# Block stack: attention, MLP, recurrent mixing, state-space scan and routed experts

A Trainium2 kernel in raw Bass, and a series of changes to it. Each change is traced through the code, then its result is given.

The kernel takes each sequence in two groups of 512 rows through the stages "head", "attention", "mlp", "rwkv", "middle", "scan" and "back", and then sends each batch entry through a routed expert. `schedule` merges the steps of all groups into one `order`, and every engine has a generator per stage that issues its own instructions step by step. Matmul results, transposes and scan decays live in eight PSUM banks, which `schedule` hands out from a first-in first-out list `idle`. Per bank, `filled` and `drained` count the tenants: `free` waits for the earlier tenants to be emptied, `full` for the bank to be written and `gone` for it to be read out. Buffers in SBUF and DRAM are ordered by further semaphores such as `hidden`, `aT_ready` and `values_done`, whose targets `Sem.at` computes from the group index.

## The inputs

The reference program's inputs, by name, type and shape:

~~~text
L0_attn_x: float32 [8, 1024, 256]
L0_attn_w_qkv: float32 [768, 256]
L0_attn_w_o: float32 [256, 256]
L0_attn_ln1_g: float32 [256]
L0_attn_ln1_b: float32 [256]
L0_attn_ln2_g: float32 [256]
L0_attn_ln2_b: float32 [256]
L0_attn_mlp_w1: float32 [1024, 256]
L0_attn_mlp_b1: float32 [1024]
L0_attn_mlp_w2: float32 [256, 1024]
L0_attn_mlp_b2: float32 [256]
L0_ffn_W_r: float32 [256, 256]
L0_ffn_W_k: float32 [256, 256]
L0_ffn_W_v: float32 [256, 256]
L0_ffn_mu_r: float32 [256]
L0_ffn_mu_k: float32 [256]
L1_attn_in_proj_w: float32 [1024, 256]
L1_attn_conv_w: float32 [512, 1, 4]
L1_attn_x_proj_w: float32 [96, 512]
L1_attn_dt_proj_w: float32 [512, 64]
L1_attn_dt_proj_b: float32 [512]
L1_attn_A_log: float32 [512, 16]
L1_attn_D: float32 [512]
L1_attn_out_proj_w: float32 [256, 512]
L1_ffn_Wr: float32 [256, 8]
L1_ffn_br: float32 [8]
L1_ffn_W1: float32 [8, 256, 1024]
L1_ffn_b1: float32 [8, 1024]
L1_ffn_W2: float32 [8, 1024, 256]
L1_ffn_b2: float32 [8, 256]
~~~

## The kernel

This version passes the check below. Parts that the changes do not touch are left out, as marked.

~~~python
from contextlib import ExitStack
import concourse.bass as bass
from concourse import mybir
ALU = mybir.AluOpType
ACT = mybir.ActivationFunctionType
AX = mybir.AxisListType
F32 = mybir.dt.float32
BF16 = mybir.dt.bfloat16
U32 = mybir.dt.uint32
P = 128
CREDIT = 4
class Sem:
    def __init__(self, nc, ctx, name, per=1, step=1):
        self.sem = ctx.enter_context(nc.semaphore(name))
        self.per, self.step = per, step
    def at(self, i, k=1):
        return self.sem, (CREDIT + i * self.per + k) * self.step
ATT0, PROBS, TURNED, QUAD = 14, 3, 4, 4
AFTER = ATT0 + 72
TILES, QUADS = 64, 16
SCAN0, INPUT_AT, DECAY_AT, OUT_AT, SUM_AT, GATE_AT = 10, -6, -2, 6, 11, 14
GATE_LOAD_AT = 20
B_LOAD_AT, U_LOAD_AT, C_LOAD_AT = -17, -11, -5
SCAN_STEPS = SCAN0 + 8 * (QUADS - 1) + GATE_AT + 1
SCAN_PERIOD = 136
COSTS = {
    "head": [2.45] * 6,
    "attention": [1.81] * 2 + [0.8] * (ATT0 - 2 + 18) + [1] * 54 + [1.5] + [1.57] * 4,
    "mlp": [1.5] * 2 + [1] * 8 + [1.31] * 8 + [4] + [1.04] * 8 + [2.5] * 3,
    "rwkv": [1.5] * 5 + [1] * 11 + [1.6] + [2.5] * 3,
    "middle": [1.68] * 2 + [1] * 8 + [1.15] * 8 + [1] * 11,
    "scan": [1] * SCAN_STEPS,
    "back": [2.26] + [1] * 4 + [2.06] * 3 + [1] * 2,
    "route": [1] * 3,
    "fetch": [1],
    "expert": [1] * 12 + [0.95] * 13,
}
THREADS = (
    (("head", "attention"), 0, 0.0, 1.0),
    (("mlp", "rwkv", "middle"), 1, 0.0, 1.0),
    (("scan",), 2, 0.041, 0.041 + SCAN_STEPS / SCAN_PERIOD),
    (("back",), 3, 0.16, 0.35),
    (("route",), 3, 0.407, 0.437),
    (("fetch",), 4, 0.437, 0.447),
    (("expert",), 4, 0.467, 0.979),
)
VECTOR_QUADS = 14 * ((5, 13),) + ((1, 4, 7, 10, 13), tuple(range(1, QUADS, 2)))
def uses_of(stage, quads=()):
    if stage == "attention":
        out = [("t1.0", 0, 1), ("t1.1", 0, 1), ("q0", 2, 3), ("q1", 4, 5), ("k0", 6, 7), ("k1", 8, 9),
               ("v0", 10, 11), ("v1", 12, 13)]
        for n in range(32):
            v, odd = divmod(n, 2)
            at = ATT0 + 4 * v
            out += [(f"s{n}", ATT0 + 8 * (n // 4), at + 1 + odd), (f"p{n}", at + 5 + odd, at + 6 + 2 * odd)]
            if n % 4 == 0:
                out.append((f"a{n // 4}", ATT0 + 2 * n + 13, ATT0 + 2 * n + 14))
        return out + [("o0", AFTER, AFTER + 1), ("o1", AFTER, AFTER + 1)]
    if stage == "mlp":
        return ([("t2.0", 0, 1), ("t2.1", 0, 1)] + [(f"h{m}", 2 + 2 * m, 3 + 2 * m) for m in range(8)]
                + [(f"m{t}", 19 + 2 * t, 20 + 2 * t) for t in range(4)])
    if stage == "rwkv":
        return [("t3.0", 0, 2), ("t3.1", 0, 3), ("rk0", 4, 6), ("rk1", 6, 8), ("rr0", 8, 9), ("rr1", 10, 11),
                ("rv0", 12, 13), ("rv1", 14, 15)]
    if stage == "middle":
        return ([("t4.0", 0, 1), ("t4.1", 0, 1)] + [(f"x{m}", 2 + 2 * m, 4 + 2 * m) for m in range(4)]
                + [(f"z{m}", 10 + 2 * m, 12 + 2 * m) for m in range(4)] + [("low", 15, 16)]
                + [(f"dt{m}", 18 + 2 * m, 22 + 2 * m) for m in range(4)])
    if stage == "scan":
        return ([(f"d{k}", SCAN0 + 2 * k + DECAY_AT, SCAN0 + 2 * k + (1 if k // 4 in quads else 0))
                 for k in range(TILES)]
                + [(f"y{m}", SCAN0 + 32 * m + SUM_AT, SCAN0 + 8 * (4 * m + 3) + GATE_AT) for m in range(4)])
    if stage == "back":
        return [("w0", 1, 2), ("w1", 3, 4), ("t5.0", 8, 9), ("t5.1", 8, 9)]
    if stage == "route":
        return [("pick", 1, 2)]
    if stage == "expert":
        return [(f"e{half}.{m}", 12 * half + 2 * m, 12 * half + 2 * m + 1) for half in range(2) for m in range(6)]
    return []
class Use:
    def __init__(self, bank, n, f):
        self.bank, self.n, self.f = bank, n, f
def schedule(batches):
# ... lines 84 to 93 left out
                    chain.append((i + lag + begin + (end - begin) * spent / total, thread, stage, which, step))
                    spent += cost
            if chain:
                chains[thread, i] = chain
    begins, ends = {}, {}
    for stage in COSTS:
        for quads in (set(VECTOR_QUADS) if stage == "scan" else {()}):
            for name, first, last in uses_of(stage, quads):
                begins.setdefault((stage, quads, first), []).append(name)
                ends.setdefault((stage, quads, last), []).append(name)
    order, uses = [], {}
    idle, counted, signalled = list(range(8)), [0] * 8, [0] * 8
    while chains:
        for key, chain in sorted(chains.items(), key=lambda c: c[1][0][:2]):
            _, _, stage, i, step = chain[0]
            quads = VECTOR_QUADS[i] if stage == "scan" else ()
            names = begins.get((stage, quads, step), ())
            thread, group = key
            waits = THREADS[thread][0] != ("scan",) and (thread, group - 1) in chains
            if len(names) <= len(idle) and not waits:
                break
        else:
            raise AssertionError("no bank is idle")
        order.append((stage, i, step))
        for name in names:
            bank = idle.pop(0)
            uses[stage, i, name] = Use(bank, counted[bank], signalled[bank])
            counted[bank] += 1
            signalled[bank] += not (stage == "scan" and name[0] == "y")
        for name in ends.get((stage, quads, step), ()):
            idle.append(uses[stage, i, name].bank)
        del chain[0]
        if not chain:
            del chains[key]
    return order, uses
def build_block_stack(nc, d):
    BATCH, SEQ, D = d["x"].shape
    KD = D // P
    GT = 4
    G = GT * P
    GROUPS = SEQ // G
    HEADS, HD = 16, 16
    WINDOW = 128
    FF = d["mlp_w1T"].shape[1]
    KF = FF // P
    ED = d["out_wT"].shape[0]
    KE = ED // P
    NS = d["A_log"].shape[1]
    RANK = d["dt_wT"].shape[0]
    TAPS = d["conv_w"].shape[1]
    EXPERTS, _, MFF = d["W1"].shape
    KM = MFF // P
    EPS = 1e-5
    MASKED = -1e30
    QSCALE = float(HD) ** -0.5
    PAIRS = HEADS // 2
    NQ = 4
    EL = P // NQ
    assert WINDOW == P and SEQ % G == 0 and HD == 16 and GROUPS == 2 and KE * 16 == TILES and NS == 4 * NQ and EL * NQ == P
    order, uses = schedule(BATCH)
    with ExitStack() as ctx:
        def sb(name, shape, dt=F32):
            return ctx.enter_context(nc.sbuf_tensor(name, shape, dt))
        banks = [ctx.enter_context(nc.psum_tensor(f"bank{i}", [P, 512], F32)) for i in range(8)]
        filled = [ctx.enter_context(nc.semaphore(f"filled{i}")) for i in range(8)]
        drained = [ctx.enter_context(nc.semaphore(f"drained{i}")) for i in range(8)]
        def free(u):
            return drained[u.bank], CREDIT + u.n
        def full(u):
            return filled[u.bank], CREDIT + u.f + 1
        def gone(u):
            return drained[u.bank], CREDIT + u.n + 1
# ... lines 166 to 192 left out
            at_col += n
        assert at_col <= 64
        not_mu = vecs[:, at_col - 2 * KD:at_col]
        y = sb("y", [P, GT, D])
        z = sb("z", [P, GT, D])
        x_in = z
        ao = z[:, :, :].rearrange("p t c -> p (t c)").rearrange("p (r a t) -> p r a t", r=4, a=2)
        nT = sb("nT", [P, KD, G])
        kT = sb("kT", [P, KD, WINDOW + G])
        v_pad = sb("v_pad", [P, 1 + GT, PAIRS, 3, HD])
        neg_max = sb("neg_max", [P, 2, HEADS])
        den = sb("den", [P, 2, HEADS])
        rden = sb("rden", [P, HEADS])
# ... lines 206 to 224 left out
        H_RING = 3
# ... lines 226 to 243 left out
        delta_dram = nc.dram_tensor("delta_dram", (2, ED, G), F32, kind="Internal").ap()
        u_dram = nc.dram_tensor("u_dram", (2, ED, G), F32, kind="Internal").ap()
        xc_dram = nc.dram_tensor("xc_dram", (2, ED, G), F32, kind="Internal").ap()
        zs_dram = nc.dram_tensor("zs_dram", (2, ED, G), F32, kind="Internal").ap()
        bc_dram = nc.dram_tensor("bc_dram", (2, 2 * NS, G), F32, kind="Internal").ap()
        x2_dram = nc.dram_tensor("x2_dram", (4, P, GT * D), F32, kind="Internal").ap()
        s_w = ctx.enter_context(nc.semaphore("weights_landed"))
        s_w_later = ctx.enter_context(nc.semaphore("later_weights_landed"))
        s_pool = ctx.enter_context(nc.semaphore("gpsimd_constants"))
        s_diag = ctx.enter_context(nc.semaphore("conv_diag_built"))
        s_a = ctx.enter_context(nc.semaphore("a_log_landed"))
        s_act = ctx.enter_context(nc.semaphore("a_rep_built"))
        s_chain = ctx.enter_context(nc.semaphore("constants_step"))
        s_dve = ctx.enter_context(nc.semaphore("vector_constants"))
        sems = []
        def sem(name, per=1, step=1):
            s = Sem(nc, ctx, name, per, step)
            sems.append(s)
            return s
# ... lines 263 to 289 left out
        ln_a, ln_b, ln_c = Norm("a", 3), Norm("b", 2), Norm("c", 1)
        carry_in = sem("carry_in")
        prob_ready = sem("prob_ready", 32)
        values_done = sem("values_done", 8)
        rden_ready = sem("rden_ready", 8)
        rden_wide_ready = sem("rden_wide_ready", 8)
        aT_ready = sem("aT_ready", 8)
        base_sum = sem("base_sum")
        base_ready = sem("base_ready")
        first_column = sem("first_column")
        hidden = sem("hidden", 2)
        mix_half = sem("mix_half", 4)
        mix_ready = sem("mix_ready", 2)
# ... lines 303 to 331 left out
        def flat(ap):
            return ap.rearrange("p t c -> p (t c)")
        def tiles(t, n):
            return flat(t[:, 2 * n:2 * n + 2, :])
        def states_kept(i, b, half):
            return state_ready.sem, CREDIT + (i // 2) * 2 * QUADS + (2 * QUADS if i % 2 else 2 * b + half + 1)
# ... lines 338 to 341 left out
        def by_vector(i, b):
            return b in VECTOR_QUADS[i]
        def out_formed(i, b):
            if by_vector(i, b):
                return hc_by_vector.sem, CREDIT + quads_by["vector"].index((i, b)) + 1
            return hc_ready.sem, CREDIT + 2 * quads_by["gpsimd"].index((i, b)) + 2
        def fetched_again(i):
            return i % 2 and i - 1 < 2 * BATCH - 4
        def loads_picked(i):
            pair, kept = i // 2, max(0, i // 2 - (BATCH - 2))
            return (CREDIT + 3 * pair - kept + (3 if fetched_again(i) else 2)) * 16
        def w1_there(i):
            return w1_picked.sem, loads_picked(i)
        def w2_there(i):
            return w2_picked.sem, loads_picked(i)
        def h_of(i, k):
            return h_rows[:, (i * TILES + k) % (4 * H_RING), :]
        def half_of(i, b, half):
            at = 4 * ((i * QUADS + b) % H_RING) + 2 * half
            return h_rows[:, at:at + 2, :]
        def twice(rows):
            return rows.rearrange("p (o t) -> p o t", o=1).broadcast_to([P, 2, G])
        def tile_at(step, offset):
            k, odd = divmod(step - SCAN0 - offset, 2)
            return k if not odd and 0 <= k < TILES else None
        def quad_at(step, offset):
            b, odd = divmod(step - SCAN0 - offset, 8)
            return b if not odd and 0 <= b < QUADS else None
        def turned(g, n):
            slot = n % TURNED
            return nT[:, slot, :] if slot < 2 else flat(x1[:, g, 2 * (slot - 2):2 * (slot - 2) + 2, :])
        def pe_transposes(e, src, u0, u1):
            for c, use in enumerate((u0, u1)):
                e.wait_ge(*free(use))
                for t in range(GT):
                    ins = e.transpose(banks[use.bank][:, t * P:(t + 1) * P], src[:, t, c * P:(c + 1) * P], ident[:, :])
                ins.then_inc(filled[use.bank], 1)
        def pe_product_T(e, use, lhsT, rhs, parts, rows=P, ready=()):
            e.wait_ge(*free(use))
            for n in range(parts):
                if ready:
                    e.wait_ge(*ready[n])
                ins = e.matmul(banks[use.bank][0:rows, :], lhsT(n), rhs(n), start=(n == 0), stop=(n == parts - 1))
            ins.then_inc(filled[use.bank], 1)
        def pe_product_rows(e, use, n, srcT, weight, parts):
            e.wait_ge(*free(use))
            for j in range(2):
                t = 2 * n + j
                for k in range(parts):
                    ins = e.matmul(banks[use.bank][:, j * D:(j + 1) * D], srcT(k, slice(t * P, (t + 1) * P)), weight(k),
                                   start=(k == 0), stop=(k == parts - 1))
            ins.then_inc(filled[use.bank], 1)
        def pe_head(e, i):
            yield from range(6)
        def pe_attention(e, i):
            g = i % GROUPS
            def use(name):
                return uses["attention", i, name]
# ... lines 400 to 447 left out
            if i == 0:
                e.wait_ge(s_w, 16 * len(WEIGHTS))
            for m, name in enumerate(("q0", "q1", "k0", "k1")):
                pe_product_T(e, use(name), lambda n: w_qkv[:, n, m * P:(m + 1) * P], lambda n: nT[:, n, :], KD,
# ... lines 452 to 463 left out
                    turn(2 * v + at)
                if beat % 8 == 5 and beat >= 13:
                    values_of((beat - 13) // 8)
                yield
            if i == 0:
                e.wait_ge(s_w_later, 16 * len(LATER_WEIGHTS))
            e.wait_ge(*aT_ready.at(i, 8))
            for n in range(GT // 2):
                pe_product_rows(e, use(f"o{n}"), n, lambda k, t: aT[:, k, t], lambda k: w_o[:, k, :], KD)
            yield
            yield from range(4)
        def pe_mlp(e, i):
            def use(name):
                return uses["mlp", i, name]
            e.wait_ge(*ln_a.out.at(i, 3))
            pe_transposes(e, zb, use("t2.0"), use("t2.1"))
            yield
            yield
            if i >= 4:
                e.wait_ge(*w_back.at(i - 4, 2))
            for m in range(KF):
                pe_product_T(e, use(f"h{m}"), lambda n: w_1[:, n, m * P:(m + 1) * P], lambda n: nb[:, n, :], KD,
                             ready=() if m else (gone(use("t2.0")), gone(use("t2.1"))))
                yield
                yield
            yield
            for t in range(GT):
                at = use(f"m{t}")
                e.wait_ge(*free(at))
                for k in range(KF):
                    if t == 0 and k % 4 == 0:
                        e.wait_ge(*hidden.at(i, k // 4 + 1))
                    ins = e.matmul(banks[at.bank][:, 0:D], hT[:, k, t * P:(t + 1) * P], w_2[:, k, :],
                                   start=(k == 0), stop=(k == KF - 1))
                ins.then_inc(filled[at.bank], 1)
                yield
                yield
            yield from range(3)
        def pe_rwkv(e, i):
            def use(name):
                return uses["rwkv", i, name]
# ... lines 505 to 526 left out
        def pe_middle(e, i):
            def use(name):
                return uses["middle", i, name]
            e.wait_ge(*ln_b.out.at(i, 2))
            pe_transposes(e, zb, use("t4.0"), use("t4.1"))
            yield
            yield
            for m in range(KE):
                pe_product_T(e, use(f"x{m}"), lambda n: w_in[:, n, m * P:(m + 1) * P], lambda n: nb[:, n, :], KD,
                             ready=() if m else (gone(use("t4.0")), gone(use("t4.1"))))
                yield
                yield
            for m in range(KE):
                pe_product_T(e, use(f"z{m}"), lambda n: w_in[:, n, ED + m * P:ED + (m + 1) * P],
                             lambda n: nb[:, n, :], KD)
                yield
# ... lines 543 to 552 left out
        def pe_scan(e, i):
            def use(name):
                return uses["scan", i, name]
            def sums(b):
                m, n = divmod(b, 4)
                at = use(f"y{m}")
                if n == 0:
                    e.wait_ge(*free(at))
                e.wait_ge(*out_formed(i, b))
                for c in range(4):
                    ins = e.matmul(banks[at.bank][32 * c:32 * c + 32, :], sum_n[:, :], h_of(i, 4 * b + c),
                                   start=(n == 0), stop=(n == 3), skip_group_check=True)
                ins.then_inc(summed.sem, 1)
            for step in range(SCAN_STEPS):
                b = quad_at(step, SUM_AT)
                if b is not None:
                    if i == 0 and b == 0:
                        e.wait_ge(s_diag, 1)
                    sums(b)
                yield
        def pe_back(e, i):
            def use(name):
                return uses["back", i, name]
            yield
            e.wait_ge(*gone(uses["scan", i, "y3"]))
            for n in range(GT // 2):
                pe_product_rows(e, use(f"w{n}"), n, lambda k, t: yg[:, k, t], lambda k: w_out[:, k, :], KE)
                yield
                yield
            yield from range(3)
            e.wait_ge(*ln_c.out.at(i, 1))
            pe_transposes(e, zc, use("t5.0"), use("t5.1"))
            yield
            yield
        def pe_route(e, b):
            yield
            at = uses["route", b, "pick"]
            e.wait_ge(*mean_ready.at(b))
            e.wait_ge(*free(at))
            for k in range(KD):
                e.matmul(banks[at.bank][0:1, 0:EXPERTS], mean[:, k:k + 1], w_route[:, k, :], start=(k == 0), stop=False)
            e.matmul(banks[at.bank][0:1, 0:EXPERTS], one[:, :], b_route[:, :],
                     start=False, stop=True).then_inc(filled[at.bank], 1)
            yield
            yield
        def pe_expert(e, i):
            e.wait_ge(*w1_there(i))
            for half in range(2):
                t0 = i % 2 * G + half * 2 * P
                for j in range(KM // 2):
                    at = uses["expert", i, f"e{half}.{j}"]
                    e.wait_ge(*free(at))
                    for m in (2 * j, 2 * j + 1):
                        for n in range(KD):
                            ins = e.matmul(banks[at.bank][:, m % 2 * 256:m % 2 * 256 + 256], w_1[:, n, m * P:(m + 1) * P],
                                           y4T[:, n, t0:t0 + 256], start=(n == 0), stop=(n == KD - 1))
                    ins.then_inc(filled[at.bank], 1)
                    yield
                    yield
                if half == 0:
                    e.wait_ge(*w2_there(i))
                for j in range(2):
                    at = uses["expert", i, f"e{half}.{4 + j}"]
                    e.wait_ge(*free(at))
                    out = banks[at.bank][:, 0:D]
                    for k in range(KM):
                        if j == 0 and k % 2 == 0:
                            e.wait_ge(*gone(uses["expert", i, f"e{half}.{k // 2}"]))
                        ins = e.matmul(out, eT[:, k, j * P:(j + 1) * P], w_2[:, k, :], start=(k == 0), stop=(k == KM - 1))
                    ins.then_inc(filled[at.bank], 1)
                    yield
                    yield
            yield
        def act_transposed(e, pair, out, func=ACT.Copy, scale=None, bias=None):
            for c, use in enumerate(pair):
                e.wait_ge(*full(use))
# ... lines 629 to 633 left out
        def act_apply(e, ln, i, k, src, dst):
            e.wait_ge(*ln.power.at(i, 2 * k + 2))
            for t in range(GT):
                ins = e.activation(dst[:, t, :], src[:, t, :], ACT.Identity, scale=ln.rstd[:, t:t + 1],
                                   bias=ln.shift[:, t:t + 1])
            ins.then_inc(ln.out.sem, 1)
# ... lines 640 to 650 left out
        def act_attention(e, i):
            g = i % GROUPS
            def use(name):
                return uses["attention", i, name]
            def copy_turned(n):
                at = use(f"p{n}")
                e.wait_ge(*full(at))
                if n >= TURNED:
                    e.wait_ge(*values_done.at(i, (n - TURNED) // QUAD + 1))
                e.activation(turned(g, n), banks[at.bank][:, :], ACT.Copy).then_inc(drained[at.bank], 1)
            def exponentials(n):
                c, p = divmod(n, PAIRS)
                e.wait_ge(*gone(use(f"s{n}")))
                for par in range(2):
                    h = 2 * p + par
                    tile = prob[:, n % PROBS, par, :]
                    ins = e.activation(tile, tile, ACT.Exp, scale=-1.0, bias=neg_max[:, c % 2, h:h + 1],
                                       accum_out=den[:, c % 2, h:h + 1])
                ins.then_inc(prob_ready.sem, 1)
            def copy_values(w):
                at = use(f"a{w}")
                e.wait_ge(*full(at))
                if w > 3:
                    e.wait_ge(*aT_ready.at(i, w - 3))
                e.activation(ao[:, w % 4, :, :], banks[at.bank][:, 0:2 * P].rearrange("p (a t) -> p a t", a=2),
                             ACT.Copy).then_inc(drained[at.bank], 1)
            yield
            if i == 0:
                e.wait_ge(s_w, 16 * len(WEIGHTS))
            act_transposed(e, (use("t1.0"), use("t1.1")), lambda c: nT[:, c, :], ACT.Identity, col["ln1_g"], col["ln1_b"])
            yield
            yield
            for m, name in enumerate(("q0", "q1")):
                at = use(name)
                e.wait_ge(*full(at))
                for par in range(2):
                    ins = e.activation(q_own[:, m, par, :], banks[at.bank][:, :], ACT.Copy, scale=col["own"][:, par:par + 1])
                ins.then_inc(drained[at.bank], 1)
                yield
                yield
# ... lines 691 to 693 left out
            for beat in range(AFTER - ATT0):
# ... lines 695 to 698 left out
                    exponentials(2 * v - 1)
                if at == 2 and 1 <= v <= 16:
                    copy_turned(2 * v - 2)
                if at == 0 and 2 <= v <= 17:
                    copy_turned(2 * v - 3)
                if beat % 8 == 6 and beat >= 14:
                    copy_values((beat - 14) // 8)
                yield
            yield from range(4)
            act_apply(e, ln_a, i, 2, y, zb)
            yield
        def norm_b(c):
            return nb[:, c, :]
        def act_mlp(e, i):
            def use(name):
                return uses["mlp", i, name]
# ... lines 715 to 742 left out
            def use(name):
                return uses["rwkv", i, name]
# ... lines 745 to 771 left out
            def use(name):
                return uses["middle", i, name]
# ... lines 774 to 802 left out
            def copy_delta(m):
                at = use(f"dt{m}")
                e.wait_ge(*u_ready.at(i, m + 1))
                e.wait_ge(*zs_stored[m].at(i))
                e.activation(delta[:, m, :], banks[at.bank][:, :], ACT.Copy).then_inc(drained[at.bank], 1)
# ... lines 808 to 821 left out
        def act_scan(e, i):
            def use(name):
                return uses["scan", i, name]
            def decays(k):
                at, m, c = use(f"d{k}"), k // 16, k % 4
                if k % 16 < 4:
                    e.wait_ge(*d_landed[c].at(i, m + 1))
                e.wait_ge(*free(at))
                e.activation(banks[at.bank][:, :], d_rows[:, c, :], ACT.Exp,
                             scale=a_rep[:, k:k + 1]).then_inc(filled[at.bank], 1)
            for step in range(SCAN_STEPS):
                if step == 0 and i == 0:
                    e.wait_ge(s_a, 16 * TILES)
                    e.activation(a_rep[:, :], a_rep[:, :], ACT.Exp).then_inc(s_act, 1)
                    e.wait_ge(s_act, 1)
                    e.activation(a_rep[:, :], a_rep[:, :], ACT.Copy, scale=-1.0).then_inc(s_act, 1)
                    e.wait_ge(s_act, 2)
                k = tile_at(step, DECAY_AT)
                if k is not None:
                    decays(k)
                yield
        def act_back(e, i):
            g = i % GROUPS
            yield from range(7)
            if i > 1:
                e.wait_ge(*full(uses["expert", i - 2, "e1.5"]))
            act_apply(e, ln_c, i, 0, x3[:, g, :, :], zc)
            yield
            yield
            if i > 1:
                e.wait_ge(*mean_sum.at(i // 2 - 1))
            for c in range(KD):
                at = uses["back", i, f"t5.{c}"]
                e.wait_ge(*full(at))
                e.activation(y4T[:, c, g * G:(g + 1) * G], banks[at.bank][:, :], ACT.Copy,
                             accum_out=sums[:, g, c:c + 1]).then_inc(drained[at.bank], 1)
            yield
        def act_route(e, b):
            yield from range(3)
# ... lines 861 to 900 left out
        def dve_attention(e, i):
            g = i % GROUPS
            def use(name):
                return uses["attention", i, name]
            def masked(n):
                c, p = divmod(n, PAIRS)
                at = use(f"s{n}")
                e.wait_ge(*full(at))
                if n >= PROBS:
                    e.wait_ge(*full(use(f"p{n - PROBS}")))
                mask = bands[:, 0:3:2, :] if (g == 0 and c == 0) else bands[:, 1:3, :]
                for par in range(2):
                    h = 2 * p + par
                    ins = e.tensor_tensor_reduce(
                        prob[:, n % PROBS, par, :].rearrange("p (a k) -> p a k", a=2),
                        banks[at.bank][:, 256 * par:256 * par + 256].rearrange("p (a k) -> p a k", a=2),
                        mask, scale=-1.0, scalar=3.0e38,
                        op0=ALU.add, op1=ALU.min, accum_out=neg_max[:, c % 2, h:h + 1])
                ins.then_inc(drained[at.bank], 1)
            def reciprocals(w):
                c, k = divmod(w, 2)
                heads = slice(8 * k, 8 * k + 8)
                e.wait_ge(*prob_ready.at(i, 4 * w + 4))
                if w > 1:
                    e.wait_ge(*rden_wide_ready.at(i, w - 1))
                e.reciprocal(rden[:, heads], den[:, c % 2, heads]).then_inc(rden_ready.sem, 1)
            if i == 0:
                e.wait_ge(s_w, 16 * len(WEIGHTS))
                for mu in ("mu_r", "mu_k"):
                    ins = e.tensor_scalar(col["not_" + mu], col[mu], -1.0, 1.0, ALU.mult, ALU.add)
                ins.then_inc(s_diag, 1)
            yield from range(7)
            e.wait_ge(*carry_in.at(i))
            for m in range(KD):
                at = use(f"k{m}")
                e.wait_ge(*full(at))
                e.tensor_copy(kT[:, m, WINDOW:WINDOW + G], banks[at.bank][:, :]).then_inc(drained[at.bank], 1)
                yield
                yield
            for n in range(GT // 2):
                at = use(f"v{n}")
                e.wait_ge(*full(at))
                for par in range(2):
                    ins = e.tensor_copy(
                        v_pad[:, 1 + 2 * n:3 + 2 * n, :, 2 * par, :],
                        banks[at.bank][:, :].rearrange("p (t a b d) -> p t a b d", t=2, b=2, d=HD)[:, :, :, par, :])
                ins.then_inc(drained[at.bank], 1)
                yield
                if n == 0:
                    yield
            for beat in range(AFTER - ATT0):
                v, at = divmod(beat, 4)
                if at in (1, 2) and v < 16:
                    masked(2 * v + at - 1)
                if beat % 8 == 2 and beat >= 10 and beat < 72:
                    reciprocals((beat - 10) // 8)
                yield
            yield
            for n in range(GT // 2):
                at = use(f"o{n}")
                e.wait_ge(*full(at))
                e.tensor_tensor(tiles(y, n), banks[at.bank][:, :], tiles(y, n), ALU.add).then_inc(drained[at.bank], 1)
            yield
            e.wait_ge(*gone(use("o0")))
# ... lines 965 to 971 left out
            def use(name):
                return uses["mlp", i, name]
# ... lines 974 to 991 left out
            def use(name):
                return uses["rwkv", i, name]
# ... lines 994 to 1042 left out
            def use(name):
                return uses["middle", i, name]
# ... lines 1045 to 1063 left out
            def gate(m):
                at = use(f"z{m}")
                e.wait_ge(*zs_half.at(i, m + 1))
                e.scalar_tensor_tensor(out=delta[:, m, :], in0=delta[:, m, :], scalar=1.0, in1=banks[at.bank][:, :],
                                       op0=ALU.add, op1=ALU.mult).then_inc(drained[at.bank], 1)
# ... lines 1069 to 1102 left out
        def dve_scan(e, i):
            def use(name):
                return uses["scan", i, name]
# ... lines 1106 to 1138 left out
            def gate(m):
# ... lines 1140 to 1142 left out
                e.scalar_tensor_tensor(out=banks[at.bank][:, :], in0=yg[:, m, :], scalar=col["D"][:, m:m + 1],
                                       in1=banks[at.bank][:, :], op0=ALU.mult, op1=ALU.add).then_inc(d_added.sem, 1)
                e.wait_ge(*d_added.at(i, m + 1))
                e.scalar_tensor_tensor(out=yg[:, m, :], in0=banks[at.bank][:, :], scalar=0.5, in1=zg[:, :],
                                       op0=ALU.mult, op1=ALU.mult).then_inc(drained[at.bank], 1)
            for step in range(SCAN_STEPS):
                k = tile_at(step, 0)
# ... lines 1150 to 1156 left out
                b = quad_at(step, GATE_AT)
                if b is not None and b % 4 == 3:
                    gate(b // 4)
                yield
        def dve_back(e, i):
            g = i % GROUPS
            yield
            yield
            e.wait_ge(*x2_landed.at(i))
            for n in range(GT // 2):
                at = uses["back", i, f"w{n}"]
                xs = tiles(x3[:, g, :, :], n)
                e.wait_ge(*full(at))
                e.tensor_tensor(xs, banks[at.bank][:, :], xs, ALU.add).then_inc(drained[at.bank], 1)
                yield
                if n == 0:
                    yield
            e.wait_ge(*gone(uses["back", i, "w0"]))
            e.wait_ge(*gone(uses["back", i, "w1"]))
            dve_stats(e, ln_c, i, 0, x3[:, g, :, :])
            yield
            yield from range(4)
        def dve_route(e, b):
            at = uses["route", b, "pick"]
            for g in range(GROUPS):
                for c in range(KD):
                    e.wait_ge(*gone(uses["back", 2 * b + g, f"t5.{c}"]))
            e.tensor_tensor(mean[:, :], sums[:, 0, :], sums[:, 1, :], ALU.add).then_inc(mean_sum.sem, 1)
            e.wait_ge(*mean_sum.at(b))
# ... lines 1186 to 1211 left out
        def pool_rstd(e, ln, i, k):
            e.wait_ge(*ln.stat.at(i, 3 * k + 3))
            e.tensor_tensor(ln.rstd[:, :], ln.rstd[:, :], power[:, :], ALU.pow).then_inc(ln.power.sem, 1)
            e.wait_ge(*ln.power.at(i, 2 * k + 1))
            e.tensor_tensor(ln.shift[:, :], ln.shift[:, :], ln.rstd[:, :], ALU.mult).then_inc(ln.power.sem, 1)
        def pool_head(e, i):
            yield
            pool_rstd(e, ln_a, i, 0)
            yield
            yield
            yield
            pool_rstd(e, ln_a, i, 1)
            yield
            yield
        def pool_attention(e, i):
            g = i % GROUPS
            def use(name):
                return uses["attention", i, name]
            def widen(w):
                k = w % 2
                e.wait_ge(*rden_ready.at(i, w + 1))
                if w > 1:
                    e.wait_ge(*full(use(f"a{w - 2}")))
                e.tensor_copy(rden_wide[:, k * P:(k + 1) * P].rearrange("p (h d) -> p h d", d=HD),
                              rden[:, 8 * k:8 * k + 8].rearrange("p (h o) -> p h o", o=1).broadcast_to([P, 8, HD])
                              ).then_inc(rden_wide_ready.sem, 1)
            def divide(w):
                c, k = divmod(w, 2)
                e.wait_ge(*gone(use(f"a{w}")))
                e.tensor_tensor(aT[:, k, c * P:(c + 1) * P], ao[:, w % 4, 0, :], ao[:, w % 4, 1, :],
                                ALU.mult).then_inc(aT_ready.sem, 1)
            yield
            e.wait_ge(*full(use("t1.0")))
            if g == 0:
                e.memset(kT[:, :, 0:WINDOW], 0.0)
                ins = e.memset(v_pad[:, 0, :, :, :], 0.0)
            else:
                e.tensor_copy(kT[:, :, 0:WINDOW], kT[:, :, G:G + WINDOW])
                ins = e.tensor_copy(v_pad[:, 0, :, :, :], v_pad[:, GT, :, :, :])
            ins.then_inc(carry_in.sem, 1)
            yield from range(ATT0 - 1)
            for beat in range(AFTER - ATT0):
                if beat % 8 == 3 and beat >= 11:
                    widen((beat - 11) // 8)
                if beat % 8 == 7 and beat >= 15:
                    divide((beat - 15) // 8)
                yield
            yield from range(3)
            pool_rstd(e, ln_a, i, 2)
            yield
            e.wait_ge(*x1_landed.at(i))
            e.tensor_tensor(x1[:, g, :, :], x1[:, g, :, :], y[:, :, :], ALU.add).then_inc(base_sum.sem, 1)
            yield
        def pool_mlp(e, i):
            g = i % GROUPS
            yield from range(6)
            if i == 0:
                e.wait_ge(s_w, 16 * len(WEIGHTS))
            e.wait_ge(*base_sum.at(i))
            e.tensor_tensor(x1[:, g, :, :], x1[:, g, :, :],
# ... lines 1272 to 1296 left out
                def tap(n, width):
                    return conv_w[:, :, n:n + 1].broadcast_to([P, KE, width])
# ... lines 1299 to 1312 left out
        def pool_scan(e, i):
            def times_b(b, half):
                m = b // 4
                if half == 0:
                    e.wait_ge(*b_landed[b % 2].at(i, b // 2 + 1))
                    if i * QUADS + b >= H_RING:
                        at = i * QUADS + b - H_RING
                        e.wait_ge(*summed.at(at // QUADS, at % QUADS + 1))
                if b % 4 == 0:
                    for c in (2 * half, 2 * half + 1):
                        e.wait_ge(*u_landed[c].at(i, m + 1))
                e.tensor_tensor(half_of(i, b, half), u_rows[:, 2 * half:2 * half + 2, :], twice(b_rows[:, b % 2, :]),
                                ALU.mult).then_inc(bx_ready.sem, 1)
            def times_c(b, half):
                rows = half_of(i, b, half)
                if half == 0:
                    e.wait_ge(*c_landed[b % 2].at(i, b // 2 + 1))
                e.wait_ge(*gone(uses["scan", i, f"d{4 * b + 2 * half + 1}"]))
                if i % 2 == 0:
                    e.wait_ge(*states_kept(i, b, half))
                e.tensor_tensor(rows, rows, twice(c_rows[:, b % 2, :]), ALU.mult).then_inc(hc_ready.sem, 1)
            for step in range(SCAN_STEPS):
                for half in range(2):
# ... lines 1336 to 1338 left out
                for half in range(2):
                    b = quad_at(step, INPUT_AT + 2 * half)
                    if b is not None:
                        times_b(b, half)
                yield
        def pool_back(e, i):
            yield from range(6)
            pool_rstd(e, ln_c, i, 0)
            yield
            yield from range(3)
        def pool_route(e, b):
            yield from range(3)
        def pool_expert(e, i):
# ... lines 1352 to 1358 left out
        def sp_head(e, i):
            yield from range(6)
        def sp_attention(e, i):
            yield from range(AFTER - 2)
            e.wait_ge(*values_done.at(i, 8))
            e.dma_start(x1[:, i % GROUPS, :, :], x_view[i]).then_inc(x1_landed.sem, 16)
            yield
            if i + 1 < 2 * BATCH:
                e.wait_ge(*aT_ready.at(i, 8))
                e.dma_start(x_in[:, :, :], x_view[i + 1]).then_inc(x_landed.sem, 16)
            yield
            yield from range(5)
        def sp_mlp(e, i):
            yield from range(30)
        def sp_rwkv(e, i):
# ... lines 1374 to 1385 left out
            def store_gate(m):
                e.wait_ge(*gone(uses["middle", i, f"z{m}"]))
                e.dma_start(zs_dram[i % 2, m * P:(m + 1) * P, :], delta[:, m, :]).then_inc(zs_stored[m].sem, 16)
# ... lines 1389 to 1412 left out
            def rows_of(m, c):
                return slice(m * P + EL * c, m * P + EL * c + EL)
# ... lines 1415 to 1446 left out
            def load_gate(m):
                rows = slice(m * P, (m + 1) * P)
                if m:
                    e.wait_ge(*gone(uses["scan", i, f"y{m - 1}"]))
                elif i:
                    e.wait_ge(*full(uses["back", i - 1, "w1"]))
                e.wait_ge(*xc_stored[m].at(i))
                e.wait_ge(*zs_stored[m].at(i))
                e.dma_start(yg[:, m, :], xc_dram[i % 2, rows, :]).then_inc(gate_landed.sem, 16)
                e.dma_start(zg[:, :], zs_dram[i % 2, rows, :]).then_inc(gate_landed.sem, 16)
# ... lines 1457 to 1480 left out
                if step >= SCAN0 + GATE_LOAD_AT and (step - SCAN0 - GATE_LOAD_AT) % 32 == 0:
                    m = (step - SCAN0 - GATE_LOAD_AT) // 32
                    if m < KE:
                        load_gate(m)
                yield
        def sp_back(e, i):
            if i > 1:
                e.wait_ge(*out_stored.at(i - 2, 2))
            e.wait_ge(*x2_stored.at(i))
            e.dma_start(flat(x3[:, i % GROUPS, :, :]), x2_dram[i % 4]).then_inc(x2_landed.sem, 16)
            yield from range(10)
        def sp_route(e, b):
            yield from range(3)
        def sp_fetch(e, i):
            if i % 2 == 0 or fetched_again(i):
# ... lines 1496 to 1498 left out
                if i:
                    e.wait_ge(*gone(uses["expert", i - 1, "e1.5"]))
                e.dma_start(w_1[:, :, :], d["W1"][bass.ds(pick, 1)].rearrange(
                    "e (k p) f -> p (e k) f", p=P)).then_inc(w1_picked.sem, 16)
                if i % 2 == 0:
                    e.dma_start(e_b1[:, :], d["b1"][bass.ds(pick, 1)].rearrange("e p k -> (e p) k")).then_inc(w1_picked.sem, 16)
                    e.dma_start(e_b2[:, :], d["b2"][bass.ds(pick, 1)].broadcast_to([P, D])).then_inc(w2_picked.sem, 16)
                e.dma_start(w_2[:, :, :], d["W2"][bass.ds(pick, 1)].rearrange(
                    "e (k p) f -> p (e k) f", p=P)).then_inc(w2_picked.sem, 16)
            yield
        def no_fetch(e, i):
            yield
# ... lines 1511 to 1520 left out
        MLP_WEIGHTS = (
# ... lines 1522 to 1524 left out
        LATER_WEIGHTS = (
# ... lines 1526 to 1536 left out
        WEIGHTS = (
# ... lines 1538 to 1550 left out
        def constants(e):
            e.wait_ge(s_pool, 1)
            e.wait_ge(s_dve, 3)
# ... lines 1554 to 1609 left out
        def _(e):
            constants(e)
            run(e, head=act_head, attention=act_attention, mlp=act_mlp, rwkv=act_rwkv, middle=act_middle,
                scan=act_scan, back=act_back, route=act_route, fetch=no_fetch, expert=act_expert)
# ... lines 1614 to 1623 left out
def kernel(**inputs):
# ... lines 1625 to 1628 left out
    def columns(v):
        return np.ascontiguousarray(v.reshape(-1, P).T)
    def transposed(v):
        return np.ascontiguousarray(v.T)
# ... lines 1633 to 1653 left out
    d = {n: nc.dram_tensor(f"in_{n}", v.shape, mybir.dt.from_np(v.dtype), kind="ExternalInput").ap()
         for n, v in arrays.items()}
    x = arrays["x"]
    d["out"] = nc.dram_tensor("out_y", x.shape, mybir.dt.from_np(x.dtype), kind="ExternalOutput").ap()
# ... lines 1658 to 1661 left out
~~~

## The check

Each version is built for the chip and then run in the instruction-level simulator with its race detector on. The run must end, and the outputs must be finite and agree with the reference within bounds. A version can fail by a data race (a PSUM bank conflict among them), a semaphore race, a deadlock, NaN or inf, wrong values, a read of memory that it has not written, or a refusal by the build. The simulator fills memory that was never written with NaN and refuses most reads of bytes that still belong to an earlier tile.

## Change 1, to the kernel above

~~~diff
--- before.py
+++ after.py
@@ -479,20 +479,20 @@
             pe_transposes(e, zb, use("t2.0"), use("t2.1"))
             yield
             yield
+            e.wait_ge(*gone(use("t2.0")))
+            e.wait_ge(*gone(use("t2.1")))
             if i >= 4:
                 e.wait_ge(*w_back.at(i - 4, 2))
             for m in range(KF):
-                pe_product_T(e, use(f"h{m}"), lambda n: w_1[:, n, m * P:(m + 1) * P], lambda n: nb[:, n, :], KD,
-                             ready=() if m else (gone(use("t2.0")), gone(use("t2.1"))))
-                yield
-                yield
-            yield
+                pe_product_T(e, use(f"h{m}"), lambda n: w_1[:, n, m * P:(m + 1) * P], lambda n: nb[:, n, :], KD)
+                yield
+                yield
+            yield
+            e.wait_ge(*hidden.at(i, 2))
             for t in range(GT):
                 at = use(f"m{t}")
                 e.wait_ge(*free(at))
                 for k in range(KF):
-                    if t == 0 and k % 4 == 0:
-                        e.wait_ge(*hidden.at(i, k // 4 + 1))
                     ins = e.matmul(banks[at.bank][:, 0:D], hT[:, k, t * P:(t + 1) * P], w_2[:, k, :],
                                    start=(k == 0), stop=(k == KF - 1))
                 ins.then_inc(filled[at.bank], 1)
~~~

In `pe_mlp` the waits on the `t2.0` and `t2.1` banks move ahead of the product loop, and one wait on `hidden.at(i, 2)` ahead of the last products replaces the two inside them. Two things are to be checked: whether both blocks of `nb` are written before the first `h0` matmul reads them, and whether `hidden.at(i, 2)` covers every block of `hT` and is reachable there.

`ready` paired each block of `nb` with its bank: `gone(use("t2.0"))` before `n` = 0 and `gone(use("t2.1"))` before `n` = 1, so `KD` is 2. Both waits now stand in the same step, ahead of all sixteen `h` matmuls. `nb[:, n, :]` is their moving operand, and the Trainium skill, "TensorE: Matmul & The Clock Gate", states that matmuls start in program order. Only the first matmul of `h0` is newly held behind `t2.1`, and `pe_product_T` puts `then_inc` on the last `n` alone, so no engine waits for it. Both blocks are written first.

`hidden` has `per` 2. The removed lines asked for count 1 before blocks 0 to 3 of `hT` and for count 2 before blocks 4 to 7; count 2 includes count 1, so all eight blocks are covered. `h0` to `h7`, with their `filled` increments, are issued before the wait. The matmuls now held back, `k` = 0 to 3 of `m0`, carry no increment, since `filled` rises only after `k` = 7. The second count cannot depend on them, so the wait is reachable.

Verdict: it passes the check.

Result: the version passed the check.

## Change 2, to the kernel above

~~~diff
--- before.py
+++ after.py
@@ -531,9 +531,10 @@
             pe_transposes(e, zb, use("t4.0"), use("t4.1"))
             yield
             yield
+            e.wait_ge(*gone(use("t4.0")))
+            e.wait_ge(*gone(use("t4.1")))
             for m in range(KE):
-                pe_product_T(e, use(f"x{m}"), lambda n: w_in[:, n, m * P:(m + 1) * P], lambda n: nb[:, n, :], KD,
-                             ready=() if m else (gone(use("t4.0")), gone(use("t4.1"))))
+                pe_product_T(e, use(f"x{m}"), lambda n: w_in[:, n, m * P:(m + 1) * P], lambda n: nb[:, n, :], KD)
                 yield
                 yield
             for m in range(KE):
@@ -566,8 +567,6 @@
             for step in range(SCAN_STEPS):
                 b = quad_at(step, SUM_AT)
                 if b is not None:
-                    if i == 0 and b == 0:
-                        e.wait_ge(s_diag, 1)
                     sums(b)
                 yield
         def pe_back(e, i):
@@ -609,6 +608,8 @@
                     ins.then_inc(filled[at.bank], 1)
                     yield
                     yield
+                for j in range(KM // 2):
+                    e.wait_ge(*gone(uses["expert", i, f"e{half}.{j}"]))
                 if half == 0:
                     e.wait_ge(*w2_there(i))
                 for j in range(2):
~~~

The change hoists the `t4` waits in `pe_middle` out of their product, repeats the waits for `eT` in `pe_expert` ahead of the products that hold them, and removes the `s_diag` wait from `pe_scan`. Two things are to be checked: whether `sum_n` is complete and ordered before the first matmul of `sums` reads it, and whether the added waits in `pe_expert` cover every block of `eT` and are reachable there.

The removed wait asked for `s_diag` at 1, which the `tensor_reduce` that writes `sum_n` reaches, ahead of group 0's `dve_attention` in the vector stream. Later in that vector stream, behind 64 `masked` instructions, the adds of `o0` and `o1` increment `drained`; the Trainium skill, "PSUM — Partial Sum Buffer", calls VectorE's queue strict FIFO. Group 0's `mlp` precedes its scan and starts with eight idle banks, all of which `t2.0`, `t2.1` and `h0` to `h5` take. Each waits on `free`, whose count includes every earlier tenant, `o0` and `o1` among them. So the tensor engine has everything the removed wait gave it before `sums(0)` reads `sum_n`.

In `pe_expert` each bank `e{half}.{j}` holds `m` = 2j and 2j + 1, so `j` = 0 to 3 cover eight blocks of `eT`, and the added loop waits on all four; the waits inside the products stay and are met by then. Their products and `filled` increments are issued before it. The matmuls newly held back, `k` = 0 to 5 at `j` = 0, carry no increment, so no drain needs them. Nor does `x0`'s first matmul, behind the `t4` waits, carry one.

Verdict: it passes the check.

Result: the version passed the check.

## Change 3, to the kernel above

This one passes the check and is taken as given; a later change starts from it.

~~~diff
--- before.py
+++ after.py
@@ -30,7 +30,7 @@
     "rwkv": [1.5] * 5 + [1] * 11 + [1.6] + [2.5] * 3,
     "middle": [1.68] * 2 + [1] * 8 + [1.15] * 8 + [1] * 11,
     "scan": [1] * SCAN_STEPS,
-    "back": [2.26] + [1] * 4 + [2.06] * 3 + [1] * 2,
+    "back": [0.3] + [2.26] + [1] * 4 + [2.06] * 3 + [1] * 2,
     "route": [1] * 3,
     "fetch": [1],
     "expert": [1] * 12 + [0.95] * 13,
@@ -45,7 +45,12 @@
     (("expert",), 4, 0.467, 0.979),
 )
 VECTOR_QUADS = 14 * ((5, 13),) + ((1, 4, 7, 10, 13), tuple(range(1, QUADS, 2)))
-def uses_of(stage, quads=()):
+def form_of(stage, i):
+    if stage == "scan":
+        return VECTOR_QUADS[i]
+    return ("early",) if stage == "back" and i == len(VECTOR_QUADS) - 1 else ()
+FORMS = {"scan": set(VECTOR_QUADS), "back": {(), ("early",)}}
+def uses_of(stage, form=()):
     if stage == "attention":
         out = [("t1.0", 0, 1), ("t1.1", 0, 1), ("q0", 2, 3), ("q1", 4, 5), ("k0", 6, 7), ("k1", 8, 9),
                ("v0", 10, 11), ("v1", 12, 13)]
@@ -67,11 +72,11 @@
                 + [(f"z{m}", 10 + 2 * m, 12 + 2 * m) for m in range(4)] + [("low", 15, 16)]
                 + [(f"dt{m}", 18 + 2 * m, 22 + 2 * m) for m in range(4)])
     if stage == "scan":
-        return ([(f"d{k}", SCAN0 + 2 * k + DECAY_AT, SCAN0 + 2 * k + (1 if k // 4 in quads else 0))
+        return ([(f"d{k}", SCAN0 + 2 * k + DECAY_AT, SCAN0 + 2 * k + (1 if k // 4 in form else 0))
                  for k in range(TILES)]
                 + [(f"y{m}", SCAN0 + 32 * m + SUM_AT, SCAN0 + 8 * (4 * m + 3) + GATE_AT) for m in range(4)])
     if stage == "back":
-        return [("w0", 1, 2), ("w1", 3, 4), ("t5.0", 8, 9), ("t5.1", 8, 9)]
+        return [("w0", 0 if form else 2, 3), ("w1", 0 if form else 4, 5), ("t5.0", 9, 10), ("t5.1", 9, 10)]
     if stage == "route":
         return [("pick", 1, 2)]
     if stage == "expert":
@@ -97,17 +102,17 @@
                 chains[thread, i] = chain
     begins, ends = {}, {}
     for stage in COSTS:
-        for quads in (set(VECTOR_QUADS) if stage == "scan" else {()}):
-            for name, first, last in uses_of(stage, quads):
-                begins.setdefault((stage, quads, first), []).append(name)
-                ends.setdefault((stage, quads, last), []).append(name)
+        for form in FORMS.get(stage, {()}):
+            for name, first, last in uses_of(stage, form):
+                begins.setdefault((stage, form, first), []).append(name)
+                ends.setdefault((stage, form, last), []).append(name)
     order, uses = [], {}
     idle, counted, signalled = list(range(8)), [0] * 8, [0] * 8
     while chains:
         for key, chain in sorted(chains.items(), key=lambda c: c[1][0][:2]):
             _, _, stage, i, step = chain[0]
-            quads = VECTOR_QUADS[i] if stage == "scan" else ()
-            names = begins.get((stage, quads, step), ())
+            form = form_of(stage, i)
+            names = begins.get((stage, form, step), ())
             thread, group = key
             waits = THREADS[thread][0] != ("scan",) and (thread, group - 1) in chains
             if len(names) <= len(idle) and not waits:
@@ -120,7 +125,7 @@
             uses[stage, i, name] = Use(bank, counted[bank], signalled[bank])
             counted[bank] += 1
             signalled[bank] += not (stage == "scan" and name[0] == "y")
-        for name in ends.get((stage, quads, step), ()):
+        for name in ends.get((stage, form, step), ()):
             idle.append(uses[stage, i, name].bank)
         del chain[0]
         if not chain:
@@ -573,10 +578,28 @@
         def pe_back(e, i):
             def use(name):
                 return uses["back", i, name]
+            def out_product(n, parts):
+                bank = banks[use(f"w{n}").bank]
+                for j in range(2):
+                    t = 2 * n + j
+                    for k in parts:
+                        ins = e.matmul(bank[:, j * D:(j + 1) * D], yg[:, k, t * P:(t + 1) * P], w_out[:, k, :],
+                                       start=(k == 0), stop=(k == KE - 1), skip_group_check=True)
+                return ins
+            early = KE - 1 if form_of("back", i) else 0
+            if early:
+                for m in range(early):
+                    e.wait_ge(*gone(uses["scan", i, f"y{m}"]))
+                for n in range(GT // 2):
+                    e.wait_ge(*free(use(f"w{n}")))
+                    out_product(n, range(early))
+            yield
             yield
             e.wait_ge(*gone(uses["scan", i, "y3"]))
             for n in range(GT // 2):
-                pe_product_rows(e, use(f"w{n}"), n, lambda k, t: yg[:, k, t], lambda k: w_out[:, k, :], KE)
+                if not early:
+                    e.wait_ge(*free(use(f"w{n}")))
+                out_product(n, range(early, KE)).then_inc(filled[use(f"w{n}").bank], 1)
                 yield
                 yield
             yield from range(3)
@@ -842,7 +865,7 @@
                 yield
         def act_back(e, i):
             g = i % GROUPS
-            yield from range(7)
+            yield from range(8)
             if i > 1:
                 e.wait_ge(*full(uses["expert", i - 2, "e1.5"]))
             act_apply(e, ln_c, i, 0, x3[:, g, :, :], zc)
@@ -1160,8 +1183,7 @@
                 yield
         def dve_back(e, i):
             g = i % GROUPS
-            yield
-            yield
+            yield from range(3)
             e.wait_ge(*x2_landed.at(i))
             for n in range(GT // 2):
                 at = uses["back", i, f"w{n}"]
@@ -1342,7 +1364,7 @@
                         times_b(b, half)
                 yield
         def pool_back(e, i):
-            yield from range(6)
+            yield from range(7)
             pool_rstd(e, ln_c, i, 0)
             yield
             yield from range(3)
@@ -1484,6 +1506,7 @@
                         load_gate(m)
                 yield
         def sp_back(e, i):
+            yield
             if i > 1:
                 e.wait_ge(*out_stored.at(i - 2, 2))
             e.wait_ge(*x2_stored.at(i))
~~~

## Change 4, on top of change 3

~~~diff
--- before.py
+++ after.py
@@ -44,7 +44,7 @@
     (("fetch",), 4, 0.437, 0.447),
     (("expert",), 4, 0.467, 0.979),
 )
-VECTOR_QUADS = 14 * ((5, 13),) + ((1, 4, 7, 10, 13), tuple(range(1, QUADS, 2)))
+VECTOR_QUADS = 14 * ((),) + ((1, 4, 7, 10, 13), tuple(range(1, QUADS, 2)))
 def form_of(stage, i):
     if stage == "scan":
         return VECTOR_QUADS[i]
@@ -201,7 +201,7 @@
         y = sb("y", [P, GT, D])
         z = sb("z", [P, GT, D])
         x_in = z
-        ao = z[:, :, :].rearrange("p t c -> p (t c)").rearrange("p (r a t) -> p r a t", r=4, a=2)
+        rdenT = z[:, 0:2, :].rearrange("p t c -> p (t c)").rearrange("p (r t) -> p r t", r=4)
         nT = sb("nT", [P, KD, G])
         kT = sb("kT", [P, KD, WINDOW + G])
         v_pad = sb("v_pad", [P, 1 + GT, PAIRS, 3, HD])
@@ -298,7 +298,7 @@
         values_done = sem("values_done", 8)
         rden_ready = sem("rden_ready", 8)
         rden_wide_ready = sem("rden_wide_ready", 8)
-        aT_ready = sem("aT_ready", 8)
+        rdenT_ready = sem("rdenT_ready", 8)
         base_sum = sem("base_sum")
         base_ready = sem("base_ready")
         first_column = sem("first_column")
@@ -472,7 +472,8 @@
                 yield
             if i == 0:
                 e.wait_ge(s_w_later, 16 * len(LATER_WEIGHTS))
-            e.wait_ge(*aT_ready.at(i, 8))
+            for w in range(8):
+                e.wait_ge(*gone(use(f"a{w}")))
             for n in range(GT // 2):
                 pe_product_rows(e, use(f"o{n}"), n, lambda k, t: aT[:, k, t], lambda k: w_o[:, k, :], KD)
             yield
@@ -690,13 +691,12 @@
                     ins = e.activation(tile, tile, ACT.Exp, scale=-1.0, bias=neg_max[:, c % 2, h:h + 1],
                                        accum_out=den[:, c % 2, h:h + 1])
                 ins.then_inc(prob_ready.sem, 1)
-            def copy_values(w):
+            def copy_rden(w):
                 at = use(f"a{w}")
                 e.wait_ge(*full(at))
                 if w > 3:
-                    e.wait_ge(*aT_ready.at(i, w - 3))
-                e.activation(ao[:, w % 4, :, :], banks[at.bank][:, 0:2 * P].rearrange("p (a t) -> p a t", a=2),
-                             ACT.Copy).then_inc(drained[at.bank], 1)
+                    e.wait_ge(*gone(use(f"a{w - 4}")))
+                e.activation(rdenT[:, w % 4, :], banks[at.bank][:, P:2 * P], ACT.Copy).then_inc(rdenT_ready.sem, 1)
             yield
             if i == 0:
                 e.wait_ge(s_w, 16 * len(WEIGHTS))
@@ -725,7 +725,7 @@
                 if at == 0 and 2 <= v <= 17:
                     copy_turned(2 * v - 3)
                 if beat % 8 == 6 and beat >= 14:
-                    copy_values((beat - 14) // 8)
+                    copy_rden((beat - 14) // 8)
                 yield
             yield from range(4)
             act_apply(e, ln_a, i, 2, y, zb)
@@ -940,6 +940,12 @@
                         mask, scale=-1.0, scalar=3.0e38,
                         op0=ALU.add, op1=ALU.min, accum_out=neg_max[:, c % 2, h:h + 1])
                 ins.then_inc(drained[at.bank], 1)
+            def divide(w):
+                c, k = divmod(w, 2)
+                at = use(f"a{w}")
+                e.wait_ge(*rdenT_ready.at(i, w + 1))
+                e.tensor_tensor(aT[:, k, c * P:(c + 1) * P], banks[at.bank][:, 0:P], rdenT[:, w % 4, :],
+                                ALU.mult).then_inc(drained[at.bank], 1)
             def reciprocals(w):
                 c, k = divmod(w, 2)
                 heads = slice(8 * k, 8 * k + 8)
@@ -947,6 +953,14 @@
                 if w > 1:
                     e.wait_ge(*rden_wide_ready.at(i, w - 1))
                 e.reciprocal(rden[:, heads], den[:, c % 2, heads]).then_inc(rden_ready.sem, 1)
+            def widen(w):
+                k = w % 2
+                e.wait_ge(*rden_ready.at(i, w + 1))
+                if w > 1:
+                    e.wait_ge(*full(use(f"a{w - 2}")))
+                e.tensor_copy(rden_wide[:, k * P:(k + 1) * P].rearrange("p (h d) -> p h d", d=HD),
+                              rden[:, 8 * k:8 * k + 8].rearrange("p (h o) -> p h o", o=1).broadcast_to([P, 8, HD])
+                              ).then_inc(rden_wide_ready.sem, 1)
             if i == 0:
                 e.wait_ge(s_w, 16 * len(WEIGHTS))
                 for mu in ("mu_r", "mu_k"):
@@ -977,6 +991,10 @@
                     masked(2 * v + at - 1)
                 if beat % 8 == 2 and beat >= 10 and beat < 72:
                     reciprocals((beat - 10) // 8)
+                if beat % 8 == 6 and beat >= 14:
+                    divide((beat - 14) // 8)
+                if beat % 8 == 3 and beat >= 11:
+                    widen((beat - 11) // 8)
                 yield
             yield
             for n in range(GT // 2):
@@ -1249,19 +1267,6 @@
             g = i % GROUPS
             def use(name):
                 return uses["attention", i, name]
-            def widen(w):
-                k = w % 2
-                e.wait_ge(*rden_ready.at(i, w + 1))
-                if w > 1:
-                    e.wait_ge(*full(use(f"a{w - 2}")))
-                e.tensor_copy(rden_wide[:, k * P:(k + 1) * P].rearrange("p (h d) -> p h d", d=HD),
-                              rden[:, 8 * k:8 * k + 8].rearrange("p (h o) -> p h o", o=1).broadcast_to([P, 8, HD])
-                              ).then_inc(rden_wide_ready.sem, 1)
-            def divide(w):
-                c, k = divmod(w, 2)
-                e.wait_ge(*gone(use(f"a{w}")))
-                e.tensor_tensor(aT[:, k, c * P:(c + 1) * P], ao[:, w % 4, 0, :], ao[:, w % 4, 1, :],
-                                ALU.mult).then_inc(aT_ready.sem, 1)
             yield
             e.wait_ge(*full(use("t1.0")))
             if g == 0:
@@ -1273,10 +1278,6 @@
             ins.then_inc(carry_in.sem, 1)
             yield from range(ATT0 - 1)
             for beat in range(AFTER - ATT0):
-                if beat % 8 == 3 and beat >= 11:
-                    widen((beat - 11) // 8)
-                if beat % 8 == 7 and beat >= 15:
-                    divide((beat - 15) // 8)
                 yield
             yield from range(3)
             pool_rstd(e, ln_a, i, 2)
@@ -1386,7 +1387,7 @@
             e.dma_start(x1[:, i % GROUPS, :, :], x_view[i]).then_inc(x1_landed.sem, 16)
             yield
             if i + 1 < 2 * BATCH:
-                e.wait_ge(*aT_ready.at(i, 8))
+                e.wait_ge(*full(uses["attention", i, "t1.1"]))
                 e.dma_start(x_in[:, :, :], x_view[i + 1]).then_inc(x_landed.sem, 16)
             yield
             yield from range(5)
~~~

The change moves `widen` and `divide` to the vector engine, copies only `rdenT` out of the bank, empties most `VECTOR_QUADS` entries, and makes the next `x_in` load wait on `t1.1`. Two things are to be checked: whether `divide` reads each `rdenT` slot between its copy and its next overwrite, and whether all accesses to `rdenT` in `z` finish before the `x_in` load writes `z`.

`copy_rden(w)` writes `rdenT` slot `w % 4` after `full` of `a{w}` and increments `rdenT_ready`. `divide(w)` waits for `rdenT_ready.at(i, w + 1)`, reads the slot and makes the bank's `drained` increment. For `w` > 3 the copy first waits for `gone(use(f"a{w - 4}"))`, which is the divide that last read the slot. Within a group each slot is read between its copy and its next overwrite.

`rdenT` is the first 512 of the 1024 columns of `z` seen flat, four slots of 128, and the `x_in` load writes all 1024. The version it starts from asked for eight `aT_ready` counts, one per divide. Now `sp_attention` asks for `full` of `t1.1`, a bank filled in step 0 of the stage.

The wait one step earlier, `values_done.at(i, 8)`, counts neither `rdenT_ready` nor `drained`. On the vector engine `divide(6)` stands in beat 62, behind the last `masked(31)`, and `divide(7)` in beat 70. Neither wait covers them, so the load's write to columns 256–383 is unordered against `divide(6)` reading slot 2: a data race on `z`.

Verdict: it fails with a data race.

Result: the version failed with a data race.

~~~text
RaceCondition: Single-core race (core 0)
WRITE(z) without proper synchronization with prior op READ(z) which is DVE instruction #195, but this WRITE is only synchronized with DVE instructions through #194. The current op is SDMA packets on HWDGE queue of SP (qSPDynamicHW) engines 0,1,2,3,4,5,6,7,8,9,10,11,12,13,14,15 (#90 on engine 0).
Prior Instruction I-7431 : DVE TensorTensor wait:S[rdenT_ready]>=11 out=[dt.float32@q_own_set+384:[[2048, 128], [1, 128]]] in=[dt.float32@bank2_set:[[512, 128], [1, 128]], dt.float32@z_set+256:[[1024, 128], [1, 128]]] op=AluOpType.mult  update:S[drained2]++1
[cut]
~~~

## Change 5, on top of change 1

~~~diff
--- before.py
+++ after.py
@@ -531,9 +531,10 @@
             pe_transposes(e, zb, use("t4.0"), use("t4.1"))
             yield
             yield
+            e.wait_ge(*gone(use("t4.0")))
+            e.wait_ge(*gone(use("t4.1")))
             for m in range(KE):
-                pe_product_T(e, use(f"x{m}"), lambda n: w_in[:, n, m * P:(m + 1) * P], lambda n: nb[:, n, :], KD,
-                             ready=() if m else (gone(use("t4.0")), gone(use("t4.1"))))
+                pe_product_T(e, use(f"x{m}"), lambda n: w_in[:, n, m * P:(m + 1) * P], lambda n: nb[:, n, :], KD)
                 yield
                 yield
             for m in range(KE):
~~~

In `pe_middle` the waits on the drained `t4.0` and `t4.1` banks move out of the first `x0` product and stand before the product loop. Two things are to be checked: whether both blocks of `nb` are written before any `x` or `z` matmul reads them, and whether both banks can drain without anything that the tensor engine issues after the new waits.

In the version it starts from, `ready[n]` gave `t4.0` for block 0 of `nb` and `t4.1` for block 1, so `KD` is 2; `KE * 16 == TILES` makes `KE` 4. The tensor engine now passes both `gone` waits, each asking `drained` for `CREDIT + u.n + 1`, in step 2 before the loop over `x0` to `x3`. The `z` products follow in the same stream. All sixteen matmuls that read `nb[:, n, :]` therefore stand behind both counts, and both blocks are written before the first read.

Each `t4` bank gets its `filled` increment on its last transpose, in step 0, and `act_transposed` waits for that through `full(use)`. The old `t4.1` wait followed one matmul of `x0`, the one with `n` = 0. `pe_product_T` increments `filled` only after `n` = 1, so the matmul now held back signals nothing and no drain can wait for it. `free(use("x0"))` is asked after the two waits instead of before them, and a wait releases no other engine. Everything else behind the new waits stood behind both already, so both banks drain.

Verdict: it passes the check.

Result: the version passed the check.
